# A change to a kernel

A Trainium2 kernel in raw Bass. Each change is traced through the code before it is run; then its result is given, and at the end why.

## The inputs

From the reference program:

~~~python
kernel_name = 'mk_cond_seq_d4_seqx_r8_fd9f0c'
~~~

The reference program's inputs, by name, type and shape:

~~~text
x: float32 [32, 32, 128]
condB_theta: float32 [32]
condB_phi: float32 [32]
itok_B_34_63: int32 [32]
fside_Bx16xSxS_0: float32 [32, 16, 32, 32]
itok_B_0_15: int32 [32]
condB_gatescore: float32 [32]
mask_Bx1xSxS_bk0: bool [32, 1, 32, 32]
L1_cond_W_ada: float32 [128, 256]
L1_cond_b_ada: float32 [256]
L1_cond_Wq: float32 [128, 128]
L1_cond_bq: float32 [128]
L1_cond_Wk: float32 [128, 128]
L1_cond_bk: float32 [128]
L1_cond_Wv: float32 [128, 128]
L1_cond_bv: float32 [128]
L1_cond_Wo: float32 [128, 128]
L1_cond_bo: float32 [128]
L1_cond_W1: float32 [128, 512]
L1_cond_b1: float32 [512]
L1_cond_W2: float32 [512, 128]
L1_cond_b2: float32 [128]
L1_cond_g2: float32 [128]
L1_cond_beta2: float32 [128]
L2_cond_down_W: float32 [32, 128]
L2_cond_down_b: float32 [32]
L2_cond_up_W: float32 [128, 32]
L2_cond_up_b: float32 [128]
L2_cond_expert_W: float32 [16, 32, 32]
L2_cond_expert_b: float32 [16, 32]
L2_cond_domain_emb: float32 [16, 32]
L2_cond_ln_gamma: float32 [128]
L2_cond_ln_beta: float32 [128]
L3_cond_Wq: float32 [128, 128]
L3_cond_bq: float32 [128]
L3_cond_Wk: float32 [128, 128]
L3_cond_bk: float32 [128]
L3_cond_Wv: float32 [128, 128]
L3_cond_bv: float32 [128]
L3_cond_Wo: float32 [128, 128]
L3_cond_bo: float32 [128]
L3_cond_W1: float32 [128, 512]
L3_cond_b1: float32 [512]
L3_cond_W2: float32 [512, 128]
L3_cond_b2: float32 [128]
L3_cond_gamma1: float32 [128]
L3_cond_beta1: float32 [128]
L3_cond_gamma2: float32 [128]
L3_cond_beta2: float32 [128]
~~~

## The kernel

This version passes the check below. Parts that the changes do not touch are left out, as marked.

~~~python
from contextlib import ExitStack
import numpy as np
import concourse.bass as bass
from concourse import mybir
F32 = mybir.dt.float32
BF16 = mybir.dt.bfloat16
I32 = mybir.dt.int32
U8 = mybir.dt.uint8
ALU = mybir.AluOpType
ACT = mybir.ActivationFunctionType
AX = mybir.AxisListType
B, S, D, F, H = 32, 32, 128, 512, 16
DH = D // H
P = 128
CHUNKS = 4
HB = B // CHUNKS
TOK = HB * S
TILES = TOK // P
TB = P // S
G = D // 32
J = 32 // DH
FC = F // P
A, E = 32, 16
EPS = 1e-5
MASKED = -1e30
MAGIC = 12582912.0
TWO_PI_HI = 6.28125
TWO_PI_LO = 2 * np.pi - TWO_PI_HI
PI_BELOW = 3.1415925
NSTAT = 6
LAYER_STEPS = ["transposes_in", "features_in", "project_qk", "residual_in", "spread_k", "copy_q", "scores",
               "softmax", "subtract", "project_v", "exps", "spread_v", "transpose_probs", "context",
               "recip", "normalise", "attn_out", "middle", "rstd_mid", "norm_mid", "residual_mid", "transposes_mid",
               "features_mid", "ffn_in", "gelu", "ffn_out", "after_ffn"]
ADAPTER_STEPS = ["adapter_transposes", "adapter_residual", "adapter_features", "adapter_down",
                 "adapter_gelu", "adapter_expert", "adapter_bias", "adapter_up", "adapter_out",
                 "adapter_rstd", "adapter_norm", "rstd_in3", "norm_in3"]
STEPS = [(name, 1) for name in ["rotate", "rstd_in1", "modulate", "scale_mask"] + LAYER_STEPS] \
    + [(name, 2) for name in ADAPTER_STEPS] + [(name, 3) for name in LAYER_STEPS]
TURNS = (
# ... lines 41 to 44 left out
COLS = {}
# ... lines 46 to 50 left out
NCOLS = sum(w for _, w in COLS.values())
ROWS = ["ada_scale", "ada_shift", "bo1", "b21", "up_b", "ln_g", "ln_b", "bo3", "b23"]
CONSTS = {}
# ... lines 54 to 58 left out
NCONSTS = sum(w for _, w in CONSTS.values())
# ... lines 60 to 62 left out
    def put(name, value):
        at, width = CONSTS[name]
        c[:, at:at + width] = value
# ... lines 66 to 78 left out
def cond_seq(nc, x, fside, mask, cols, rows, consts, w_ada, w1, w3, experts, up_wT, scalars, steps,
             domains, out):
    with ExitStack() as ctx:
        def sb(name, shape, dt=F32):
            return ctx.enter_context(nc.sbuf_tensor(name, shape, dt))
        def sem(name):
            return ctx.enter_context(nc.semaphore(name))
# ... lines 86 to 96 left out
        def col(name):
            at, width = COLS[name]
            return cols_sb[:, at:at + width]
        def row(name):
            return rows_sb[:, ROWS.index(name), :]
        def const(name, rows_=P):
            at, width = CONSTS[name]
            return const_sb[0:rows_, at:at + width]
        ident = const("ident")
        wq, wk, wv, wo, wf1, wf2 = ({} for _ in range(6))
        for layer in (1, 3):
# ... lines 108 to 117 left out
        emb = sb("emb", [P, P])
        ada_seq = sb("ada_seq", [P, 2 * D])
        of_token = sb("of_token", [P, B, S])
        hot = sb("hot", [E + 1, 6, B])
        wselT = sb("wselT", [A, B, A])
        ebias = sb("ebias", [A, B])
        bo_all = sb("bo_all", [P, 2, D])
        half_pow = sb("half_pow", [P, TILES])
        mask_b = sb("mask_b", [P, B, S], BF16)
        ident_b = sb("ident_b", [P, P], BF16)
        causal_b = sb("causal_b", [P, S], BF16)
        def each(name, shape, dt=F32):
            return [sb(f"{name}_{c}", shape, dt) for c in range(CHUNKS)]
        xin = each("xin", [P, TILES, D])
        xrot = each("xrot", [P, TILES, D])
        res = each("res", [P, TILES, D])
        res_b = each("res_b", [P, TILES, D])
        mid = each("mid", [P, TILES, D])
        mid_b = each("mid_b", [P, TILES, D])
        post = each("post", [P, TILES, D])
        post_b = each("post_b", [P, TILES, D])
        norm = each("norm", [P, TILES, D])
        stats = each("stats", [P, TILES, NSTAT])
        mv = each("mv", [P, TILES, 2])
        rstd = each("rstd", [P, TILES])
        feat = each("feat", [P, TOK])
        qT = each("qT", [P, TOK])
        ks = each("ks", [P, J, HB, S])
        vs = each("vs", [P, HB, J, 32])
        bias = sb("bias", [P, B, J, S])
        sc = each("sc", [P, HB, J, S])
        peak = each("peak", [P, HB, J])
        pt = each("pt", [P, HB, J, S])
        rsum = each("rsum", [P, TOK])
        ctxT = each("ctxT", [P, TOK])
        act = [k[:, :, :, :].rearrange("p j b s -> p (j b s)").rearrange("p (c n) -> p c n", c=FC) for k in ks]
        hid = [t[0:A, :] for t in ctxT]
        hid2 = [t[0:A, :] for t in rsum]
        ps = [ctx.enter_context(nc.psum_tensor(f"ps_{c}", [P, 4 * TOK], F32)) for c in range(CHUNKS)]
        def slot(c, i, width=TOK):
            return ps[c][:, i * TOK:i * TOK + width]
        def slot_tiles(c, i):
            return slot(c, i).rearrange("p (t n) -> p t n", t=TILES)
        (consts_in, cols_in, ada_rows_in, rows_in, wada_in, small_in, steps_in, up_in, expert_in,
         mask_in, out_done) = (
            sem(n) for n in ("consts_in", "cols_in", "ada_rows_in", "rows_in", "wada_in", "small_in",
                             "steps_in", "up_in", "expert_in", "mask_in", "out_done"))
        w_in = {1: sem("w1_in"), 3: sem("w3_in")}
        x_in = [sem("x_in_0"), sem("x_in_rest")]
        bias_in = [sem(f"bias_in_{c}") for c in range(CHUNKS)]
        (pool_setup, angles_set, sin_set, rot_spread, rot_set, emb_angle, emb_silu, emb_set,
         dve_steps, hot_set, sel_made, sel_set, bo_made, bo_set, small_set, seq_made) = (
            sem(n) for n in ("pool_setup", "angles_set", "sin_set", "rot_spread", "rot_set", "emb_angle",
                             "emb_silu", "emb_set", "dve_steps", "hot_set", "sel_made",
                             "sel_set", "bo_made", "bo_set", "small_set", "seq_made"))
        def per_chunk(name):
            return [sem(f"{name}_{c}") for c in range(CHUNKS)]
        (mask_scaled, ada_made, modulated, transposed, feat_ready, stats_done, scale_made, normed, projected,
         k_spread, q_copied, v_spread, scored, softmax_steps, subtracted, exped, prob_T, ctx_made,
         recip_made, ctx_ready, tokens_made, mid_ready, res_b_ready, mid_b_ready, ffn1_made, ffn_act, post_ready,
         adapter_made, down_act, adapter_steps) = (
            per_chunk(n) for n in ("mask_scaled", "ada_made", "modulated", "transposed", "feat_ready", "stats_done",
                                   "scale_made", "normed", "projected", "k_spread", "q_copied", "v_spread", "scored",
                                   "softmax_steps", "subtracted", "exped", "prob_T", "ctx_made", "recip_made",
                                   "ctx_ready", "tokens_made", "mid_ready", "res_b_ready", "mid_b_ready",
                                   "ffn1_made", "ffn_act", "post_ready", "adapter_made", "down_act",
                                   "adapter_steps"))
        def upto(layer, count, each_layer):
            return (layer // 2) * each_layer + count
        TRANSPOSE = {"in1": 1, "mid1": 2, "adapter": 3, "in3": 4, "mid3": 5}
        PRODUCT = {"attn1": 1, "ffn1": 2, "up": 3, "attn3": 4, "ffn3": 5}
        NORM = {"in1": 0, "mid1": 1, "adapter": 2, "in3": 3, "mid3": 4}
        NORMED = {"mid1": 1, "in3": 2, "mid3": 3}
        MIDDLE = {"mid1": 1, "adapter": 2, "mid3": 3}
        STAT_STEPS = 2 * TILES
        SCALE_STEPS = 2
        def rows_of(tensor, c, b0=0, b1=HB):
            return tensor[c][:, b0:b1].rearrange("p b j s -> p (b j) s")
        def score_rows(c, b0=0, b1=HB):
            return ps[c][:, b0 * P:b1 * P].rearrange("p (n s) -> p n s", s=S)
        def peaks(c, b0=0, b1=HB):
            return peak[c][:, b0:b1, :].rearrange("p b j -> p (b j)").unsqueeze(2)\
                .to_broadcast([P, (b1 - b0) * J, S])
        LAST = CHUNKS - 1
        experts_ps, ebias_ps = ps[LAST][0:A, 0:A * B], ps[LAST][A:2 * A, 0:B]
        seq_ps = slot(2, 0)
        rot_ps, bo1_ps, bo3_ps = slot(1, 2, B // TB * 9), slot(1, 3, D), slot(0, 1, D)
        BANK = HB // 2
        SOFTMAX_STEPS = {1: 5, 3: 4}
        def run_steps(parts):
            done = [0] * CHUNKS
            for c in map(int, TURNS):
                name, layer = STEPS[done[c]]
                done[c] += 1
                if name in parts:
                    parts[name](layer, c)
        block = ctx.enter_context(nc.Block())
        @block.sync
        def _(sp):
            sp.dma_start(scalar_sb[:, :, :], scalars).then_inc(small_in, 16)
            sp.dma_start(const_sb[:, :], consts).then_inc(consts_in, 16)
# ... lines 219 to 222 left out
            sp.dma_start(cols_sb[:, :], cols).then_inc(cols_in, 16)
            sp.dma_start(w_sb[1][:, :], w1).then_inc(w_in[1], 16)
            sp.dma_start(rows_sb[:, 2:, :], rows[2:, :].partition_broadcast(P)).then_inc(rows_in, 16)
            for c in range(1, CHUNKS):
                sp.dma_start(xin[c][:, :, :], x[:, c * TILES:(c + 1) * TILES, :]).then_inc(x_in[1], 16)
            for g in range(G):
                sp.dma_start(mask_u8[g * S:(g + 1) * S, :, :], mask).then_inc(mask_in, 16)
            for c in range(CHUNKS):
                b0, b1 = c * HB, (c + 1) * HB
                sp.dma_start(bias[:, b0:b1], fside[:, b0:b1]).then_inc(bias_in[c], 16)
            sp.dma_start(w_sb[3][:, :], w3).then_inc(w_in[3], 16)
            for c in range(CHUNKS):
                sp.wait_ge(post_ready[c], 2 + TILES)
                dst = out.rearrange("(u b) s d -> (b s) u d", b=TB)[:, c * TILES:(c + 1) * TILES, :]
                sp.dma_start(dst, post[c][:, :, :]).then_inc(out_done, 16)
            sp.wait_ge(out_done, 16 * CHUNKS)
        @block.gpsimd
        def _(pool):
            pool.memset(half_pow[:, :], -0.5).then_inc(pool_setup, 1)
            pool.memset(emb[:, B:P], 0.0).then_inc(pool_setup, 1)
            pool.wait_ge(consts_in, 16)
            pool.tensor_copy(of_token[:, :, :],
                             ident[:, 0:B].unsqueeze(2).to_broadcast([P, B, S])).then_inc(pool_setup, 1)
            def norm_scale(which, c):
                pool.wait_ge(stats_done[c], (NORM[which] + 1) * STAT_STEPS)
                pool.tensor_scalar(rstd[c][:, :], mv[c][:, :, 1], EPS, 1.0, ALU.add, ALU.mult).then_inc(scale_made[c], 1)
                pool.wait_ge(scale_made[c], SCALE_STEPS * NORM[which] + 1)
                pool.tensor_tensor(rstd[c][:, :], rstd[c][:, :], half_pow[:, :], ALU.pow).then_inc(scale_made[c], 1)
            def scale_mask(c):
                b0, b1 = c * HB, (c + 1) * HB
                pool.wait_ge(mask_in, 16 * G)
                pool.memset(vs[c][:, :, :, :], 0.0).then_inc(mask_scaled[c], 1)
                pool.tensor_scalar(mask_b[:, b0:b1, :], mask_u8[:, b0:b1, :], MASKED, None,
                                   ALU.mult).then_inc(mask_scaled[c], 1)
            def add_row(dst, src, what):
                return pool.tensor_tensor(dst, src, what.unsqueeze(1).to_broadcast([P, TILES, D]), ALU.add)
            def residual_in(layer, c):
                pool.wait_ge(bo_set, layer // 2 + 1)
                if layer == 1:
                    pool.wait_ge(modulated[c], 4 + 2 * TILES)
                else:
                    pool.wait_ge(adapter_steps[c], 1 + 2 * TILES)
                add_row(res_b[c][:, :, :], res[c][:, :, :], bo_all[:, layer // 2, :]).then_inc(res_b_ready[c], 1)
            def residual_mid(layer, c):
                pool.wait_ge(mid_ready[c], MIDDLE[f"mid{layer}"])
                pool.wait_ge(rows_in, 16)
                add_row(mid_b[c][:, :, :], mid[c][:, :, :], row(f"b2{layer}")).then_inc(mid_b_ready[c], 1)
                if layer == 3:
                    t0 = c * TILES
                    gate = rot[:, t0:t0 + TILES, 8:9].to_broadcast([P, TILES, D])
                    for n, (what, op) in enumerate([(res[c][:, :, :], ALU.subtract), (gate, ALU.mult),
                                                    (res[c][:, :, :], ALU.add)]):
                        pool.wait_ge(mid_b_ready[c], upto(3, n + 1, 1))
                        pool.tensor_tensor(mid_b[c][:, :, :], mid_b[c][:, :, :], what,
                                           op).then_inc(mid_b_ready[c], 1)
            def subtract(layer, c):
                if layer == 1:
                    pool.wait_ge(softmax_steps[c], 4)
                    pool.tensor_tensor(rows_of(sc, c, BANK), rows_of(sc, c, BANK), peaks(c, BANK),
                                       ALU.subtract).then_inc(subtracted[c], 1)
            def adapter_residual(c):
                pool.wait_ge(post_ready[c], 1)
                add_row(post_b[c][:, :, :], post[c][:, :, :], row("up_b")).then_inc(post_ready[c], 1)
            run_steps({
                "rstd_in1": lambda layer, c: norm_scale("in1", c), "scale_mask": lambda layer, c: scale_mask(c),
                "residual_in": residual_in, "subtract": subtract,
                "rstd_mid": lambda layer, c: norm_scale(f"mid{layer}", c), "residual_mid": residual_mid,
                "adapter_residual": lambda layer, c: adapter_residual(c),
                "adapter_rstd": lambda layer, c: norm_scale("adapter", c),
                "rstd_in3": lambda layer, c: norm_scale("in3", c)})
        @block.scalar
        def _(sca):
# ... lines 295 to 304 left out
            sca.dma_start(expert_sb[E:E + 1, 0:A * A].rearrange("p (o a) -> p o a", o=A),
                          consts[0:A, at:at + A].unsqueeze(0)).then_inc(expert_in, 16)
            sca.dma_start(up_sb[:, :], up_wT).then_inc(up_in, 16)
            tables = ["silu"]
            def log_exp_tables():
                if tables[0] != "log_exp":
                    sca.preload_act_table_set("natural_log_exp_and_others")
                    tables[0] = "log_exp"
            log_exp_tables()
            def take_experts():
                sca.wait_ge(sel_made, 1)
                sca.copy(wselT[:, :, :].rearrange("a b o -> a o b"),
                         experts_ps.rearrange("a (o b) -> a o b", b=B)).then_inc(sel_set, 1)
                sca.copy(ebias[:, :], ebias_ps).then_inc(sel_set, 1)
            def features(which, c, at_slot, affine=None):
                sca.wait_ge(transposed[c], TRANSPOSE[which])
                sca.wait_ge(cols_in, 16)
                if affine:
                    ins = sca.activation(feat[c][:, :], slot(c, at_slot), ACT.Identity, scale=col(affine[0]),
                                         bias=col(affine[1]))
                else:
                    ins = sca.activation(feat[c][:, :], slot(c, at_slot), ACT.Copy)
                ins.then_inc(feat_ready[c], 1)
            def features_in(layer, c):
                features(f"in{layer}", c, 3, ("gin3", "bin3") if layer == 3 else None)
            def features_mid(layer, c):
                features(f"mid{layer}", c, 0, (f"g{layer}", f"beta{layer}"))
            def copy_q(layer, c):
                sca.wait_ge(cols_in, 16)
                sca.wait_ge(projected[c], upto(layer, 2, 3))
                sca.activation(qT[c][:, :], slot(c, 0), ACT.Identity, bias=col(f"bq{layer}")).then_inc(q_copied[c], 1)
            def spread_v(layer, c):
                sca.wait_ge(projected[c], upto(layer, 3, 3))
                sca.wait_ge(mask_scaled[c], 1)
                for g in range(G):
                    src = slot(c, 1)[g * 32:(g + 1) * 32, :].rearrange("p (n d) -> p n d", d=DH)
                    dst = vs[c][g * 32:(g + 1) * 32].rearrange("p b j f -> p (b j) f")
                    sca.copy(dst[:, :, g * DH:(g + 1) * DH], src).then_inc(v_spread[c], 1)
            def exps(layer, c):
                sca.wait_ge(softmax_steps[c], upto(layer, SOFTMAX_STEPS[layer], SOFTMAX_STEPS[1]))
                if layer == 1:
                    sca.wait_ge(subtracted[c], 1)
                log_exp_tables()
                sca.activation(rows_of(sc, c), rows_of(sc, c), ACT.Exp).then_inc(exped[c], 1)
            def recip(layer, c):
                sca.wait_ge(ctx_made[c], upto(layer, 1, 2))
                log_exp_tables()
                sca.activation(rsum[c][:, :], slot(c, 2), ACT.Ln).then_inc(recip_made[c], 1)
                sca.wait_ge(recip_made[c], upto(layer, 1, 2))
                sca.activation(rsum[c][:, :], rsum[c][:, :], ACT.Exp, scale=-1.0).then_inc(recip_made[c], 1)
            def gelu(layer, c):
                func = ACT.Gelu_apprx_sigmoid if layer == 1 else ACT.Gelu
                tables[0] = "gelu"
                for i in range(FC):
                    sca.wait_ge(ffn1_made[c], upto(layer, 2 * (i // 2) + 2, FC))
                    sca.activation(act[c][:, i, :], slot(c, i), func,
                                   bias=col(f"b1{layer}")[:, i:i + 1]).then_inc(ffn_act[c], 1)
            def adapter_gelu(c):
                sca.wait_ge(adapter_made[c], 1)
                tables[0] = "gelu"
                sca.activation(hid[c], slot(c, 0)[0:A, :], ACT.Gelu,
                               bias=col("down_b")[0:A, :]).then_inc(down_act[c], 1)
            run_steps({
                "rotate": lambda layer, c: take_experts() if c == LAST else None,
                "features_in": features_in, "copy_q": copy_q, "spread_v": spread_v, "exps": exps, "recip": recip,
                "features_mid": features_mid, "gelu": gelu,
                "adapter_features": lambda layer, c: features("adapter", c, 3),
                "adapter_gelu": lambda layer, c: adapter_gelu(c)})
        @block.tensor
        def _(pe):
            def transpose_tiles(src, c, at_slot, tile_ready=None):
                for t in range(TILES):
                    if tile_ready:
                        pe.wait_ge(tile_ready[0], tile_ready[1] + t)
                    last = pe.transpose(slot(c, at_slot)[:, t * P:(t + 1) * P], src[c][:, t, :], ident)
                last.then_inc(transposed[c], 1)
            pe.wait_ge(consts_in, 16)
            pe.wait_ge(sin_set, 1)
            pe.matmul(rot_ps, const("to_tokens", TB),
                      rot4[:, :, :].rearrange("p t c -> p (t c)"), start=True, stop=True).then_inc(rot_spread, 1)
            def choose_experts():
                pe.wait_ge(expert_in, 48)
                pe.wait_ge(hot_set, 1)
                for o in range(A):
                    pe.matmul(experts_ps[:, o * B:(o + 1) * B], expert_sb[:, o * A:(o + 1) * A],
                              hot[:, 5, :], start=True, stop=True)
                pe.matmul(ebias_ps, expert_sb[0:E, A * A:A * A + A], hot[0:E, 5, :], start=True,
                          stop=False)
                pe.matmul(ebias_ps, expert_sb[0:E, A * A + A:A * A + 2 * A], hot[0:E, 1, :],
                          start=False, stop=True).then_inc(sel_made, 1)
            pe.wait_ge(wada_in, 16)
# ... lines 396 to 398 left out
            def bv_out(layer, where):
                pe.wait_ge(w_in[layer], 16)
                pe.matmul(where, col(f"bv{layer}").to_broadcast([P, P]), wo[layer], start=True,
                          stop=True).then_inc(bo_made, 1)
            def ada(c):
# ... lines 404 to 416 left out
            def transposes_in(layer, c):
                if layer == 1:
                    if c == 1:
                        pe.wait_ge(bo_set, 1)
                    transpose_tiles(res, c, 3, (modulated[c], 4 + TILES + 1))
                else:
                    transpose_tiles(norm, c, 3, (normed[c], (NORMED["in3"] - 1) * TILES + 1))
            def project_qk(layer, c):
                pe.wait_ge(feat_ready[c], TRANSPOSE[f"in{layer}"])
                for i, w in ((2, wk[layer]), (0, wq[layer])):
                    pe.matmul(slot(c, i), w, feat[c][:, :], start=True, stop=True).then_inc(projected[c], 1)
            def project_v(layer, c):
                pe.wait_ge(softmax_steps[c], 2 if layer == 1 else upto(3, SOFTMAX_STEPS[3], SOFTMAX_STEPS[1]))
                for b in range(HB):
                    for g in range(G):
                        last = pe.matmul(slot(c, 1)[g * 32:(g + 1) * 32, b * 32:(b + 1) * 32],
                                         feat[c][:, b * S:(b + 1) * S], wv[layer][:, g * 32:(g + 1) * 32],
                                         start=True, stop=True)
                last.then_inc(projected[c], 1)
            def scores(layer, c):
# ... lines 437 to 441 left out
                for b0 in range(0, HB, BANK):
                    if layer == 1:
                        at = c * HB + b0
                        masks = mask_b[:, at:at + BANK, :].unsqueeze(2).to_broadcast([P, BANK, J, S])
                    else:
                        masks = causal_b[:, :].unsqueeze(1).to_broadcast([P, BANK * J, S])
                    pe.matmul(ps[c][:, b0 * P:(b0 + BANK) * P], ident_b[:, :], masks, start=True, stop=False)
                    for b in range(b0, b0 + BANK):
# ... lines 450 to 454 left out
            def context(layer, c):
                pe.wait_ge(prob_T[c], upto(layer, 1, 1))
                pe.wait_ge(v_spread[c], upto(layer, J, J))
                for j in range(J):
                    last = pe.matmul(slot(c, 2)[32 * j:32 * j + 32, :], const("ones_diag"), pt[c][:, :, j, :],
                                     start=True, stop=True)
                last.then_inc(ctx_made[c], 1)
                for b in range(HB):
                    for j in range(J):
                        last = pe.matmul(slot(c, 0)[32 * j:32 * j + 32, b * S:(b + 1) * S],
                                         vs[c][:, b, j, :], pt[c][:, b, j, :], start=True, stop=True)
                last.then_inc(ctx_made[c], 1)
            def attn_out(layer, c):
                pe.wait_ge(ctx_ready[c], upto(layer, 1, 1))
                for t in range(TILES):
                    last = pe.matmul(slot(c, 3)[:, t * D:(t + 1) * D], ctxT[c][:, t * P:(t + 1) * P], wo[layer],
                                     start=True, stop=True)
                last.then_inc(tokens_made[c], 1)
            def transposes_mid(layer, c):
                transpose_tiles(norm, c, 0, (normed[c], (NORMED[f"mid{layer}"] - 1) * TILES + 1))
            def ffn_in(layer, c):
                pe.wait_ge(feat_ready[c], TRANSPOSE[f"mid{layer}"])
                for i in range(FC):
                    pe.matmul(slot(c, i), wf1[layer][:, i * P:(i + 1) * P], feat[c][:, :], start=True,
                              stop=True).then_inc(ffn1_made[c], 1)
            def ffn_out(layer, c):
                for t in range(TILES):
                    for i in range(FC):
                        if t == 0:
                            pe.wait_ge(ffn_act[c], upto(layer, max(i + 1, 2), FC))
                        last = pe.matmul(slot(c, 0)[:, t * D:(t + 1) * D], act[c][:, i, t * P:(t + 1) * P],
                                         wf2[layer][:, i, :], start=(i == 0), stop=(i == FC - 1))
                last.then_inc(tokens_made[c], 1)
            def adapter_transposes(c):
                pe.wait_ge(post_ready[c], 1)
                transpose_tiles(post, c, 3)
                if c == 0:
                    bv_out(3, bo3_ps)
            def adapter_down(c):
                pe.wait_ge(feat_ready[c], TRANSPOSE["adapter"])
                pe.matmul(slot(c, 0)[0:A, :], col("down_wT"), feat[c][:, :], start=True, stop=True)\
                    .then_inc(adapter_made[c], 1)
            def adapter_expert(c):
                pe.wait_ge(down_act[c], 1)
                for b in range(HB):
                    last = pe.matmul(slot(c, 2)[0:A, b * S:(b + 1) * S], wselT[:, c * HB + b, :],
                                     hid[c][:, b * S:(b + 1) * S], start=True, stop=True)
                last.then_inc(adapter_made[c], 1)
            def adapter_up(c):
                pe.wait_ge(adapter_steps[c], 1)
                pe.wait_ge(up_in, 16)
                for t in range(TILES):
                    last = pe.matmul(slot(c, 0)[:, t * D:(t + 1) * D], hid2[c][:, t * P:(t + 1) * P], up_sb[:, :],
                                     start=True, stop=True)
                last.then_inc(tokens_made[c], 1)
            run_steps({
                "rotate": lambda layer, c: choose_experts() if c == LAST else None,
                "rstd_in1": lambda layer, c: ada(c), "transposes_in": transposes_in, "project_qk": project_qk,
                "scores": scores, "project_v": project_v, "context": context,
                "attn_out": attn_out, "transposes_mid": transposes_mid, "ffn_in": ffn_in, "ffn_out": ffn_out,
                "adapter_transposes": lambda layer, c: adapter_transposes(c),
                "adapter_down": lambda layer, c: adapter_down(c),
                "adapter_expert": lambda layer, c: adapter_expert(c),
                "adapter_up": lambda layer, c: adapter_up(c)})
        @block.vector
        def _(dve):
            linked = [0]
            def link(ins):
                linked[0] += 1
                ins.then_inc(dve_steps, 1)
                dve.wait_ge(dve_steps, linked[0])
            def reduce_angle(a, t, turns, phase):
                link(dve.tensor_scalar(t, a, 1 / (2 * np.pi), turns, ALU.mult, ALU.add))
                link(dve.tensor_scalar(t, t, MAGIC, None, ALU.add))
                link(dve.tensor_scalar(t, t, -MAGIC, None, ALU.add))
                link(dve.scalar_tensor_tensor(a, t, -TWO_PI_HI, a, ALU.mult, ALU.add))
                link(dve.scalar_tensor_tensor(a, t, -float(TWO_PI_LO), a, ALU.mult, ALU.add))
                link(dve.tensor_scalar(a, a, phase, PI_BELOW, ALU.add, ALU.min))
                return dve.tensor_scalar(a, a, -PI_BELOW, None, ALU.max)
            dve.wait_ge(small_in, 16)
            link(dve.tensor_copy(rot4[:, :, 8], scalar_sb[:, 2, :]))
            for which in range(2):
                src = scalar_sb[:, which, :]
                for i in (0, 1):
                    dve.tensor_scalar(angle[:, :, 2 * which + i], src, float(np.pi / 2), None, ALU.add)
                dve.tensor_copy(angle[:, :, 4 + 2 * which], src)
                last = dve.tensor_scalar(angle[:, :, 5 + 2 * which], src, -1.0, None, ALU.mult)
            link(last)
            reduce_angle(angle[:, :, :], turn[:, :, :], 0.0, 0.0).then_inc(angles_set, 1)
            dve.wait_ge(consts_in, 16)
            dve.wait_ge(steps_in, 16)
            link(dve.tensor_copy(emb_t[:, :], steps_sb[:, :]))
            link(dve.tensor_scalar(emb_e[:, :], emb_t[:, :], 40.0, const("freq"), ALU.mult, ALU.mult))
            reduce_angle(emb_e[:, :], emb_t[:, :], const("turns"), const("phase")).then_inc(emb_angle, 1)
            dve.wait_ge(rot_spread, 1)
            dve.tensor_copy(rot[:, :, :].rearrange("p t c -> p (t c)"), rot_ps).then_inc(rot_set, 1)
            def one_hot_domains():
                dve.wait_ge(expert_in, 48)
                link(dve.tensor_copy(hot[:, 0, :], domain_sb[:, :]))
                link(dve.tensor_scalar(hot[:, 2, :], hot[:, 0, :], 0.0, float(E - 1), ALU.max, ALU.min))
                dve.tensor_tensor(hot[:, 3, :], hot[:, 0, :], hot[:, 2, :], ALU.is_equal)
                link(dve.tensor_scalar(hot[:, 1, :], hot[:, 2, :], const("expert_no", E + 1), None, ALU.is_equal))
                link(dve.scalar_tensor_tensor(hot[:, 4, :], hot[:, 1, :], const("row_e", E + 1), hot[:, 3, :],
                                              ALU.subtract, ALU.mult))
                dve.tensor_scalar(hot[:, 5, :], hot[:, 4, :], const("row_e", E + 1), None,
                                  ALU.add).then_inc(hot_set, 1)
            def small_operands():
                dve.tensor_copy(causal_b[:, :], const("causal"))
                dve.tensor_copy(ident_b[:, :], ident).then_inc(small_set, 1)
            def norm_stats(which, c, src, tile_ready=None):
                n = NORM[which] * STAT_STEPS
                for t in range(TILES):
                    if tile_ready:
                        dve.wait_ge(tile_ready[0], tile_ready[1] + t)
                    dve.bn_stats(stats[c][:, t, :], src[c][:, t, :]).then_inc(stats_done[c], 1)
                for t in range(TILES):
                    dve.wait_ge(stats_done[c], n + t + 1)
                    dve.bn_aggr(mv[c][:, t, :], stats[c][:, t, :]).then_inc(stats_done[c], 1)
            def norm_apply(which, c, src):
                dve.wait_ge(scale_made[c], SCALE_STEPS * (NORM[which] + 1))
                for t in range(TILES):
                    dve.scalar_tensor_tensor(norm[c][:, t, :], src[c][:, t, :], mv[c][:, t, 0:1],
                                             rstd[c][:, t:t + 1].to_broadcast([P, D]), ALU.subtract,
                                             ALU.mult).then_inc(normed[c], 1)
            def rotate(c):
                dve.wait_ge(x_in[min(c, 1)], 16 if c == 0 else 16 * (CHUNKS - 1))
                dve.wait_ge(rot_set, 1)
                t0 = c * TILES
                x4 = xin[c][:, :, :].rearrange("p t (i f) -> p t i f", f=4)
                x5 = xin[c][:, :, :].rearrange("p t (i a f) -> p t i a f", a=2, f=2)
                sin_part = norm[c][:, :, :].rearrange("p t (i a f) -> p t i a f", a=2, f=2)
                s4 = rot[:, t0:t0 + TILES, 4:8].rearrange("p t (a f) -> p t a f", f=2)
                for i in range(2):
                    dve.tensor_tensor(sin_part[:, :, :, :, i], x5[:, :, :, :, 1 - i],
                                      s4[:, :, :, i].unsqueeze(2).to_broadcast([P, TILES, D // 4, 2]),
                                      ALU.mult).then_inc(modulated[c], 1)
                dve.tensor_tensor(xrot[c][:, :, :].rearrange("p t (i f) -> p t i f", f=4), x4,
                                  rot[:, t0:t0 + TILES, 0:4].unsqueeze(2).to_broadcast([P, TILES, D // 4, 4]),
                                  ALU.mult).then_inc(modulated[c], 1)
                if c == 0:
                    dve.wait_ge(ada_rows_in, 16)
                    link(dve.tensor_scalar(row("ada_scale"), row("ada_scale"), 1.0, None, ALU.add))
                    dve.wait_ge(seq_made, 1)
                    dve.tensor_tensor(ada_seq[:, :], seq_ps, rows_sb[:, 0:2, :].rearrange("p r n -> p (r n)"),
                                      ALU.add).then_inc(emb_set, 1)
                dve.wait_ge(modulated[c], 3)
                dve.tensor_tensor(xrot[c][:, :, :], xrot[c][:, :, :], norm[c][:, :, :],
                                  ALU.add).then_inc(modulated[c], 1)
                dve.wait_ge(modulated[c], 4)
                norm_stats("in1", c, xrot)
                if c == 0:
                    small_operands()
            def modulate(c):
                dve.wait_ge(ada_made[c], 1)
                dve.wait_ge(scale_made[c], SCALE_STEPS * (NORM["in1"] + 1))
                ada = ps[c][:, 0:2 * TOK].rearrange("p (t r n) -> p t r n", t=TILES, r=2)
                for t in range(TILES):
                    dve.scalar_tensor_tensor(norm[c][:, t, :], xrot[c][:, t, :], mv[c][:, t, 0:1],
                                             ada[:, t, 0, :], ALU.subtract, ALU.mult).then_inc(modulated[c], 1)
                for t in range(TILES):
                    dve.wait_ge(modulated[c], 4 + t + 1)
                    dve.scalar_tensor_tensor(res[c][:, t, :], norm[c][:, t, :], rstd[c][:, t:t + 1],
                                             ada[:, t, 1, :], ALU.mult, ALU.add).then_inc(modulated[c], 1)
                if c == 0:
                    dve.wait_ge(bo_made, 1)
                    dve.wait_ge(rows_in, 16)
                    dve.tensor_tensor(bo_all[:, 0, :], bo1_ps, row("bo1"), ALU.add).then_inc(bo_set, 1)
            def spread_k(layer, c):
                dve.wait_ge(projected[c], upto(layer, 1, 3))
                dve.wait_ge(cols_in, 16)
                dve.scalar_tensor_tensor(ks[c][:, :, :, :].rearrange("p j b s -> p j (b s)"),
                                         slot(c, 2).unsqueeze(1).to_broadcast([P, J, TOK]), col(f"bk{layer}"),
                                         const("kspread").unsqueeze(2).to_broadcast([P, J, TOK]), ALU.add,
                                         ALU.mult).then_inc(k_spread[c], 1)
                if layer == 1 and c == 0:
                    one_hot_domains()
            def softmax(layer, c):
                banks = [(0, BANK), (BANK, HB)]
                src = [score_rows(c, *bank) for bank in banks]
                dst = [rows_of(sc, c, *bank) for bank in banks]
                if layer == 1:
                    dve.wait_ge(bias_in[c], 16)
                    for i, (b0, b1) in enumerate(banks):
                        dve.wait_ge(scored[c], i + 1)
                        dve.tensor_tensor(dst[i], src[i],
                                          bias[:, c * HB + b0:c * HB + b1].rearrange("p b j s -> p (b j) s"),
                                          ALU.add).then_inc(softmax_steps[c], 1)
                for i, (b0, b1) in enumerate(banks):
# ... lines 643 to 645 left out
                        dve.wait_ge(scored[c], upto(3, i + 1, 2))
                    dve.tensor_reduce(peak[c][:, b0:b1, :].rearrange("p b j -> p (b j)"),
                                      dst[i] if layer == 1 else src[i], AX.X, ALU.max).then_inc(softmax_steps[c], 1)
                if layer == 1:
                    dve.wait_ge(softmax_steps[c], 3)
                    dve.tensor_tensor(dst[0], dst[0], peaks(c, *banks[0]), ALU.subtract).then_inc(softmax_steps[c], 1)
                else:
                    for i, bank in enumerate(banks):
                        dve.wait_ge(softmax_steps[c], upto(3, i + 1, SOFTMAX_STEPS[1]))
                        dve.tensor_tensor(dst[i], src[i], peaks(c, *bank), ALU.subtract).then_inc(softmax_steps[c], 1)
            def transpose_probs(layer, c):
                dve.wait_ge(exped[c], upto(layer, 1, 1))
                dve.transpose(pt[c][:, :, :, :].rearrange("p b j s -> p (b j s)"),
                              sc[c][:, :, :, :].rearrange("p b j s -> p (b j s)")).then_inc(prob_T[c], 1)
            def normalise(layer, c):
                dve.wait_ge(ctx_made[c], upto(layer, 2, 2))
                dve.wait_ge(recip_made[c], upto(layer, 2, 2))
                dve.tensor_tensor(ctxT[c][:, :], slot(c, 0), rsum[c][:, :], ALU.mult).then_inc(ctx_ready[c], 1)
            def middle(layer, c):
                dve.wait_ge(tokens_made[c], PRODUCT[f"attn{layer}"])
                dve.wait_ge(res_b_ready[c], upto(layer, 1, 1))
                dve.tensor_tensor(mid[c][:, :, :], slot_tiles(c, 3), res_b[c][:, :, :],
                                  ALU.add).then_inc(mid_ready[c], 1)
                dve.wait_ge(mid_ready[c], MIDDLE[f"mid{layer}"])
                norm_stats(f"mid{layer}", c, mid)
            def norm_mid(layer, c):
                norm_apply(f"mid{layer}", c, mid)
            def after_ffn(layer, c):
                dve.wait_ge(tokens_made[c], PRODUCT[f"ffn{layer}"])
                if layer == 1:
                    dve.wait_ge(mid_b_ready[c], 1)
                    dve.tensor_tensor(post[c][:, :, :], slot_tiles(c, 0), mid_b[c][:, :, :],
                                      ALU.add).then_inc(post_ready[c], 1)
                else:
                    dve.wait_ge(mid_b_ready[c], upto(3, 4, 1))
                    for t in range(TILES):
                        dve.scalar_tensor_tensor(post[c][:, t, :], slot_tiles(c, 0)[:, t, :],
                                                 rot[:, c * TILES + t, 8:9], mid_b[c][:, t, :], ALU.mult,
                                                 ALU.add).then_inc(post_ready[c], 1)
            def adapter_bias(c):
                dve.wait_ge(adapter_made[c], 2)
                if c == 0:
                    dve.wait_ge(bo_made, 2)
                    dve.tensor_tensor(bo_all[:, 1, :], bo3_ps, row("bo3"), ALU.add).then_inc(bo_set, 1)
                dve.tensor_tensor(hid2[c].rearrange("a (b s) -> a b s", b=HB),
                                  slot(c, 2)[0:A, :].rearrange("a (b s) -> a b s", b=HB),
                                  ebias[:, c * HB:(c + 1) * HB].unsqueeze(2).to_broadcast([A, HB, S]),
                                  ALU.add).then_inc(adapter_steps[c], 1)
            def adapter_out(c):
                dve.wait_ge(tokens_made[c], PRODUCT["up"])
                dve.wait_ge(post_ready[c], 2)
                dve.tensor_tensor(mid[c][:, :, :], slot_tiles(c, 0), post_b[c][:, :, :],
                                  ALU.add).then_inc(mid_ready[c], 1)
                dve.wait_ge(mid_ready[c], MIDDLE["adapter"])
                norm_stats("adapter", c, mid)
            def adapter_norm(c):
                dve.wait_ge(scale_made[c], SCALE_STEPS * (NORM["adapter"] + 1))
                for t in range(TILES):
                    dve.scalar_tensor_tensor(norm[c][:, t, :], mid[c][:, t, :], mv[c][:, t, 0:1], row("ln_g"),
                                             ALU.subtract, ALU.mult).then_inc(adapter_steps[c], 1)
                for t in range(TILES):
                    dve.wait_ge(adapter_steps[c], 1 + t + 1)
                    dve.scalar_tensor_tensor(res[c][:, t, :], norm[c][:, t, :], rstd[c][:, t:t + 1],
                                             row("ln_b"), ALU.mult, ALU.add).then_inc(adapter_steps[c], 1)
                norm_stats("in3", c, res, (adapter_steps[c], 1 + TILES + 1))
            def norm_in3(c):
                norm_apply("in3", c, res)
            run_steps({
                "rotate": lambda layer, c: rotate(c), "modulate": lambda layer, c: modulate(c),
                "spread_k": spread_k, "softmax": softmax, "transpose_probs": transpose_probs,
                "normalise": normalise, "middle": middle, "norm_mid": norm_mid, "after_ffn": after_ffn,
                "adapter_bias": lambda layer, c: adapter_bias(c), "adapter_out": lambda layer, c: adapter_out(c),
                "adapter_norm": lambda layer, c: adapter_norm(c), "norm_in3": lambda layer, c: norm_in3(c)})
def kernel(**inputs):
    import concourse.bacc as bacc
    from concourse.bass_utils import run_bass_kernel_spmd as run
    a = {name: np.asarray(value) for name, value in inputs.items()}
    def layer(prefix):
        heads_swapped = a[prefix + "Wo"].reshape(G, J, DH, D).transpose(1, 0, 2, 3).reshape(D, D)
        parts = [a[prefix + n] for n in ("Wq", "Wk", "Wv")] + [heads_swapped, a[prefix + "W1"]]
        w2 = a[prefix + "W2"].reshape(FC, P, D).transpose(1, 0, 2).reshape(P, FC * D)
        return np.concatenate(parts + [w2], axis=1)
    def column(name):
        v = a[name].reshape(-1, P if a[name].size >= P else a[name].size)
        if name.endswith("bv"):
            v = v.reshape(G, J, DH).transpose(1, 0, 2).reshape(1, D)
        return np.pad(v, ((0, 0), (0, P - v.shape[1]))).T
    l1, l2, l3 = "L1_cond_", "L2_cond_", "L3_cond_"
    column_names = [l1 + n for n in ("bq", "bk", "bv", "g2", "beta2", "b1")] + \
        [l3 + n for n in ("bq", "bk", "bv", "gamma1", "beta1", "gamma2", "beta2", "b1")] + [l2 + "down_b"]
    row_names = [l1 + "b_ada", l1 + "bo", l1 + "b2", l2 + "up_b", l2 + "ln_gamma", l2 + "ln_beta",
                 l3 + "bo", l3 + "b2"]
    per_tile = (B // TB, TB)
    arrays = {
        "x": a["x"].reshape(B // TB, P, D).transpose(1, 0, 2),
        "fside": a["fside_Bx16xSxS_0"].reshape(B, G, J, S, S).transpose(1, 3, 0, 2, 4).reshape(P, B, J, S),
        "mask": a["mask_Bx1xSxS_bk0"].reshape(B, S, S).transpose(1, 0, 2),
        "cols": np.concatenate([column(n) for n in column_names] + [a[l2 + "down_W"].T], axis=1),
        "rows": np.concatenate([a[n] for n in row_names]).reshape(len(ROWS), D),
        "consts": shape_constants(),
        "w_ada": a[l1 + "W_ada"],
        "w1": layer(l1),
        "w3": layer(l3),
        "experts": np.concatenate([a[l2 + "expert_W"].reshape(E, A * A), a[l2 + "expert_b"],
                                   a[l2 + "domain_emb"]], axis=1),
        "up_wT": a[l2 + "up_W"].T,
        "scalars": np.stack([a[n].reshape(per_tile).T for n in ("condB_theta", "condB_phi", "condB_gatescore")],
                            axis=1),
        "steps": a["itok_B_34_63"],
        "domains": a["itok_B_0_15"],
    }
    arrays = {name: np.ascontiguousarray(v) for name, v in arrays.items()}
    nc = bacc.Bacc("TRN2", target_bir_lowering=False, num_devices=1)
    args = [nc.dram_tensor(f"in_{name}", v.shape, mybir.dt.from_np(v.dtype), kind="ExternalInput").ap()
            for name, v in arrays.items()]
    out = nc.dram_tensor("out", (B, S, D), F32, kind="ExternalOutput").ap()
    cond_seq(nc, *args, out)
    r = run(nc, [{f"in_{name}": v for name, v in arrays.items()}], core_ids=[0])
    return r.results[0]["out"]
~~~

## The check

Each version is built for the chip and then run in the instruction-level simulator with its race detector on. The run must end, and the outputs must be finite and agree with the reference within bounds. A version can fail by a data race, a semaphore race, a deadlock, NaN or inf, wrong values, a read of memory that it has not written, or a refusal by the build. The simulator fills memory that was never written with NaN and refuses most reads of bytes that still belong to an earlier tile.

## Change 1, to the kernel above

~~~diff
--- before.py
+++ after.py
@@ -140,6 +140,7 @@
         stats = each("stats", [P, TILES, NSTAT])
         mv = each("mv", [P, TILES, 2])
         rstd = each("rstd", [P, TILES])
+        shift = each("shift", [P, TILES])
         feat = each("feat", [P, TOK])
         qT = each("qT", [P, TOK])
         ks = each("ks", [P, J, HB, S])
@@ -190,7 +191,7 @@
         NORMED = {"mid1": 1, "in3": 2, "mid3": 3}
         MIDDLE = {"mid1": 1, "adapter": 2, "mid3": 3}
         STAT_STEPS = 2 * TILES
-        SCALE_STEPS = 2
+        SCALES = {"in1": 0, "mid1": 2, "adapter": 4 + TILES, "in3": 6 + TILES, "mid3": 8 + 2 * TILES}
         def rows_of(tensor, c, b0=0, b1=HB):
             return tensor[c][:, b0:b1].rearrange("p b j s -> p (b j) s")
         def score_rows(c, b0=0, b1=HB):
@@ -245,9 +246,15 @@
                              ident[:, 0:B].unsqueeze(2).to_broadcast([P, B, S])).then_inc(pool_setup, 1)
             def norm_scale(which, c):
                 pool.wait_ge(stats_done[c], (NORM[which] + 1) * STAT_STEPS)
+                n = SCALES[which]
                 pool.tensor_scalar(rstd[c][:, :], mv[c][:, :, 1], EPS, 1.0, ALU.add, ALU.mult).then_inc(scale_made[c], 1)
-                pool.wait_ge(scale_made[c], SCALE_STEPS * NORM[which] + 1)
+                pool.wait_ge(scale_made[c], n + 1)
                 pool.tensor_tensor(rstd[c][:, :], rstd[c][:, :], half_pow[:, :], ALU.pow).then_inc(scale_made[c], 1)
+                if which in NORMED:
+                    pool.wait_ge(scale_made[c], n + 2)
+                    for t in range(TILES):
+                        pool.tensor_scalar(shift[c][:, t:t + 1], mv[c][:, t, 0:1], rstd[c][:, t:t + 1], -1.0, ALU.mult,
+                                           ALU.mult).then_inc(scale_made[c], 1)
             def scale_mask(c):
                 b0, b1 = c * HB, (c + 1) * HB
                 pool.wait_ge(mask_in, 16 * G)
@@ -327,6 +334,15 @@
                 ins.then_inc(feat_ready[c], 1)
             def features_in(layer, c):
                 features(f"in{layer}", c, 3, ("gin3", "bin3") if layer == 3 else None)
+            def norm_apply(which, c, src):
+                for t in range(TILES):
+                    sca.wait_ge(scale_made[c], SCALES[which] + 2 + t + 1)
+                    sca.activation(norm[c][:, t, :], src[c][:, t, :], ACT.Identity, scale=rstd[c][:, t:t + 1],
+                                   bias=shift[c][:, t:t + 1]).then_inc(normed[c], 1)
+            def norm_mid(layer, c):
+                norm_apply(f"mid{layer}", c, mid)
+            def norm_in3(c):
+                norm_apply("in3", c, res)
             def features_mid(layer, c):
                 features(f"mid{layer}", c, 0, (f"g{layer}", f"beta{layer}"))
             def copy_q(layer, c):
@@ -367,7 +383,7 @@
             run_steps({
                 "rotate": lambda layer, c: take_experts() if c == LAST else None,
                 "features_in": features_in, "copy_q": copy_q, "spread_v": spread_v, "exps": exps, "recip": recip,
-                "features_mid": features_mid, "gelu": gelu,
+                "norm_mid": norm_mid, "norm_in3": lambda layer, c: norm_in3(c), "features_mid": features_mid, "gelu": gelu,
                 "adapter_features": lambda layer, c: features("adapter", c, 3),
                 "adapter_gelu": lambda layer, c: adapter_gelu(c)})
         @block.tensor
@@ -570,12 +586,6 @@
                 for t in range(TILES):
                     dve.wait_ge(stats_done[c], n + t + 1)
                     dve.bn_aggr(mv[c][:, t, :], stats[c][:, t, :]).then_inc(stats_done[c], 1)
-            def norm_apply(which, c, src):
-                dve.wait_ge(scale_made[c], SCALE_STEPS * (NORM[which] + 1))
-                for t in range(TILES):
-                    dve.scalar_tensor_tensor(norm[c][:, t, :], src[c][:, t, :], mv[c][:, t, 0:1],
-                                             rstd[c][:, t:t + 1].to_broadcast([P, D]), ALU.subtract,
-                                             ALU.mult).then_inc(normed[c], 1)
             def rotate(c):
                 dve.wait_ge(x_in[min(c, 1)], 16 if c == 0 else 16 * (CHUNKS - 1))
                 dve.wait_ge(rot_set, 1)
@@ -606,7 +616,7 @@
                     small_operands()
             def modulate(c):
                 dve.wait_ge(ada_made[c], 1)
-                dve.wait_ge(scale_made[c], SCALE_STEPS * (NORM["in1"] + 1))
+                dve.wait_ge(scale_made[c], SCALES["in1"] + 2)
                 ada = ps[c][:, 0:2 * TOK].rearrange("p (t r n) -> p t r n", t=TILES, r=2)
                 for t in range(TILES):
                     dve.scalar_tensor_tensor(norm[c][:, t, :], xrot[c][:, t, :], mv[c][:, t, 0:1],
@@ -668,8 +678,6 @@
                                   ALU.add).then_inc(mid_ready[c], 1)
                 dve.wait_ge(mid_ready[c], MIDDLE[f"mid{layer}"])
                 norm_stats(f"mid{layer}", c, mid)
-            def norm_mid(layer, c):
-                norm_apply(f"mid{layer}", c, mid)
             def after_ffn(layer, c):
                 dve.wait_ge(tokens_made[c], PRODUCT[f"ffn{layer}"])
                 if layer == 1:
@@ -699,7 +707,7 @@
                 dve.wait_ge(mid_ready[c], MIDDLE["adapter"])
                 norm_stats("adapter", c, mid)
             def adapter_norm(c):
-                dve.wait_ge(scale_made[c], SCALE_STEPS * (NORM["adapter"] + 1))
+                dve.wait_ge(scale_made[c], SCALES["adapter"] + 2)
                 for t in range(TILES):
                     dve.scalar_tensor_tensor(norm[c][:, t, :], mid[c][:, t, :], mv[c][:, t, 0:1], row("ln_g"),
                                              ALU.subtract, ALU.mult).then_inc(adapter_steps[c], 1)
@@ -708,14 +716,12 @@
                     dve.scalar_tensor_tensor(res[c][:, t, :], norm[c][:, t, :], rstd[c][:, t:t + 1],
                                              row("ln_b"), ALU.mult, ALU.add).then_inc(adapter_steps[c], 1)
                 norm_stats("in3", c, res, (adapter_steps[c], 1 + TILES + 1))
-            def norm_in3(c):
-                norm_apply("in3", c, res)
             run_steps({
                 "rotate": lambda layer, c: rotate(c), "modulate": lambda layer, c: modulate(c),
                 "spread_k": spread_k, "softmax": softmax, "transpose_probs": transpose_probs,
-                "normalise": normalise, "middle": middle, "norm_mid": norm_mid, "after_ffn": after_ffn,
+                "normalise": normalise, "middle": middle, "after_ffn": after_ffn,
                 "adapter_bias": lambda layer, c: adapter_bias(c), "adapter_out": lambda layer, c: adapter_out(c),
-                "adapter_norm": lambda layer, c: adapter_norm(c), "norm_in3": lambda layer, c: norm_in3(c)})
+                "adapter_norm": lambda layer, c: adapter_norm(c)})
 def kernel(**inputs):
     import concourse.bacc as bacc
     from concourse.bass_utils import run_bass_kernel_spmd as run
~~~

### Trace

1. The hunks, in order.
- New SBUF tensors `shift_0..3`, `[P, TILES]` fp32.
- `SCALE_STEPS = 2` is replaced by the `SCALES` table of bases for `scale_made[c]`.
- Pool `norm_scale`: base `n`, then, for names in `NORMED`, a wait on `n + 2` and TILES `tensor_scalar` writes of `shift`.
- ScalarE gains `norm_apply`, `norm_mid` and `norm_in3`: they read `mid` or `res`, `rstd` and `shift`, write `norm`, and increment `normed[c]`.
- The ScalarE step table gains both names.
- VectorE loses `norm_apply`, its two wrappers and its two table entries. `modulate` and `adapter_norm` wait by `SCALES`.

2. Constants. HB = 32/4 = 8, TOK = 256, TILES = 2. So `SCALES` is in1 0, mid1 2, adapter 6, in3 8, mid3 12.

3. Counts on `scale_made[c]`. Pool runs in1: 1, 2; in1 is not in `NORMED`. mid1, n=2: 3, 4, then shifts at 5, 6. adapter, n=6: 7, 8, no shift. in3, n=8: 9, 10, shifts 11, 12. mid3, n=12: 13, 14, shifts 15, 16. Each base equals the total before it. `modulate` waits for 2, `adapter_norm` for 8, and ScalarE for 5 and 6, 11 and 12, 15 and 16. All are exact. Only Pool increments this semaphore, in its own order, so no other increment can meet a wait.

4. Counts on `normed[c]`. ScalarE adds 2 per call: mid1 1, 2; in3 3, 4; mid3 5, 6. PE waits `(NORMED[...] - 1) * TILES + 1 + t`: 1 and 2, 3 and 4, 5 and 6. All producers of `normed` are now on ScalarE, since VectorE's block is gone. No mixed increments.

5. Is the Pool chain itself ordered? `shift` reads `rstd`, written by the pow with increment n+2, and `pool.wait_ge(scale_made[c], n + 2)` stands between. The Trainium skill's GPSIMD reference warns that consecutive Pool instructions do not order the cores against each other; here the wait is present, and every access keeps to its own partitions. The two shift writes touch different columns. `mv` was final when `stats_done` reached `(NORM+1)*4`: mid1 at 8, in3 at 16, mid3 at 20.

6. Are the new operands legal? Pool `tensor_scalar`: input `mv[c][:, t, 0:1]` and output `shift[c][:, t:t+1]` are both `[P, 1]` fp32 in SBUF, with one pointer scalar and one immediate. No PSUM is touched. ScalarE: scale and bias are `[P,1]` fp32 SBUF operands, the form `features` already uses through `col(...)`; the Trainium skill's ScalarE page gives `func(scale * in + bias)` with per-partition pointers. Input and output are `[128, 128]` in SBUF. Identity is a cheap function found in every table set, and the code tracks only `log_exp` against `gelu`, so `tables[0]` stays truthful.

7. Is the arithmetic equal? shift = mean * rstd * -1, and norm = rstd*x - mean*rstd = (x - mean)*rstd. Rounding differs only in fp32 last places. `rstd` already holds (var+EPS)^-0.5 at n+2. The sign and the tile index match.

8. Are the inputs of ScalarE finished? For mid: VectorE writes `mid`, waits `mid_ready`, runs `bn_stats`, which increments `stats_done`; Pool waits on that and ScalarE waits on Pool. For in3: `res` tile t is awaited through `adapter_steps` 4+t before its `bn_stats`, and both tiles precede count 16 of `stats_done`. So tile 1 of `res` is complete before even t=0 on ScalarE. Closed by `tile_ready[1] + t`.

9. Does ScalarE overwrite `norm` while someone reads it? At mid1, the earlier readers are `modulate`'s second loop on VectorE. Its completion is carried by `modulated[c]` 7 and 8, which PE awaits in `transposes_in` before the attention that leads to `middle`. At in3, the reader is `adapter_norm`'s second loop, completed through `adapter_steps` 4 and 5, awaited before `bn_stats`. At mid3, the readers are PE's transposes of in3; `transposed` precedes `feat_ready`, `projected` and all of layer 3. In the other direction, VectorE's `adapter_norm` writes `norm` after PE's mid1 transposes, which waited for ScalarE's two writes and precede `tokens_made`. Ordered.

10. Who overwrites ScalarE's other inputs? `rstd` is rewritten by Pool at adapter after `stats_done` 12, whose chain runs back through `adapter_up`, the first feed-forward, PE's wait on `normed` 2, and thus ScalarE's completed reads. `shift` is next written at in3, later still. `mv` is rewritten by `bn_aggr` at adapter: Pool's shift reads were completed at count 6, which ScalarE awaited before `normed` 2. From in3 to mid3 the same chain runs through `normed` 4. `mid` is rewritten in `adapter_out` after `tokens_made` 3, behind `normed` 2. Between adapter and in3, `rstd` readers are VectorE's, done by `adapter_steps` 5.

11. Did the removed VectorE block order anything else? It held only the `scale_made` wait. After `norm_mid`, the chunk's next VectorE step is `after_ffn`, which waits on `tokens_made`, and PE gets there only past `normed`. PSUM slot 0, written by `transposes_mid`, was last read by `normalise`, whose `ctx_ready` PE awaited in `attn_out`. Slots 2 and 3 form the other 2 KiB bank, and `middle`'s read of slot 3 finished before `stats_done`. No bank conflict arises.

12. Can ScalarE now block a cycle? Pool, ScalarE, PE and VectorE walk the same `TURNS`. `norm_mid` comes directly after `rstd_mid`, and `norm_in3` after `rstd_in3`, for the same chunk. The new ScalarE wait needs only steps earlier in that order. `take_experts` at `rotate` of chunk 3 needs `hot_set` from `spread_k` of chunk 0; PE has that same need at the same turn, and no norm step of chunk 0 needs a later turn. The string of `TURNS` is left out, but this argument depends only on its being shared. The lambda for `norm_in3` takes both arguments; `norm_mid` has the two-argument form.

13. Leftovers. No printed line still uses `SCALE_STEPS`; the lines left out of `ada`, `scores` and `softmax` cannot be checked for it. `shift` adds 8 bytes per partition per chunk, a small growth. No printed tensor has the name `shift_c`.

14. Weighing. The riskiest new access is ScalarE's write of `norm[c]` at in3, after VectorE's `adapter_norm` read it; it is closed by the `adapter_steps` waits inside `norm_stats("in3", ...)` and the `stats_done` to `scale_made` chain. Counts, lifetimes, operands and order all hold, so the forecast is a pass.

Verdict before the run: it passes the check (chance of passing: 93 in 100).

### Result

The version passed the check. It also gave the right result on a Trainium2 chip.

## Why change 1 passed

A near version failed with a data race:

~~~text
RaceCondition: Single-core race (core 0)
WRITE(mv_0) without proper synchronization with prior op READ(mv_0) which is Pool instruction #65, but this WRITE is only synchronized with Pool instructions through #64.
Prior Instruction I-197 :  PL TensorScalarPtr wait:S[scale_made_0]>=10 out=[dt.float32@shift_0_set:[[2, 128], [1, 1]]] in=[dt.float32@mv_0_set:[[4, 128], [1, 1]], dt.float32@rstd_0_set:[[2, 128], [1, 1]], -1] op0=AluOpType.mult reverse0=False op1=AluOpType.mult reverse1=False apply_transpose=False is_tensor_scalar_addr=False is_scalar_tensor_tensor=False is_tensor_tensor_scan=False negate_second_output=False  update:S[scale_made_0]++1
[cut]
~~~

From that version to this one (the hunks that bear on the fault; 2 others are left out):

~~~diff
--- before.py
+++ after.py
@@ -192,5 +192,5 @@
         MIDDLE = {"mid1": 1, "adapter": 2, "mid3": 3}
         STAT_STEPS = 2 * TILES
-        SCALE_STEPS = 2 + TILES
+        SCALES = {"in1": 0, "mid1": 2, "adapter": 4 + TILES, "in3": 6 + TILES, "mid3": 8 + 2 * TILES}
         def rows_of(tensor, c, b0=0, b1=HB):
             return tensor[c][:, b0:b1].rearrange("p b j s -> p (b j) s")
@@ -247,12 +247,13 @@
             def norm_scale(which, c):
                 pool.wait_ge(stats_done[c], (NORM[which] + 1) * STAT_STEPS)
-                n = SCALE_STEPS * NORM[which]
+                n = SCALES[which]
                 pool.tensor_scalar(rstd[c][:, :], mv[c][:, :, 1], EPS, 1.0, ALU.add, ALU.mult).then_inc(scale_made[c], 1)
                 pool.wait_ge(scale_made[c], n + 1)
                 pool.tensor_tensor(rstd[c][:, :], rstd[c][:, :], half_pow[:, :], ALU.pow).then_inc(scale_made[c], 1)
-                pool.wait_ge(scale_made[c], n + 2)
-                for t in range(TILES):
-                    pool.tensor_scalar(shift[c][:, t:t + 1], mv[c][:, t, 0:1], rstd[c][:, t:t + 1], -1.0, ALU.mult,
-                                       ALU.mult).then_inc(scale_made[c], 1)
+                if which in NORMED:
+                    pool.wait_ge(scale_made[c], n + 2)
+                    for t in range(TILES):
+                        pool.tensor_scalar(shift[c][:, t:t + 1], mv[c][:, t, 0:1], rstd[c][:, t:t + 1], -1.0, ALU.mult,
+                                           ALU.mult).then_inc(scale_made[c], 1)
             def scale_mask(c):
                 b0, b1 = c * HB, (c + 1) * HB
@@ -707,5 +708,5 @@
                 norm_stats("adapter", c, mid)
             def adapter_norm(c):
-                dve.wait_ge(scale_made[c], SCALE_STEPS * NORM["adapter"] + 2)
+                dve.wait_ge(scale_made[c], SCALES["adapter"] + 2)
                 for t in range(TILES):
                     dve.scalar_tensor_tensor(norm[c][:, t, :], mid[c][:, t, :], mv[c][:, t, 0:1], row("ln_g"),
~~~

The place most easily broken is the reuse of `mv` between the adapter norm and the in3 norm. VectorE's `bn_aggr` for in3 rewrites `mv[c]` at the end of `adapter_norm`, and the only Pool progress that VectorE awaits in that function before it is `scale_made[c]`.

In this version `if which in NORMED:` gives the adapter norm no shift. Pool makes only increments 7 and 8 there: its one read of `mv` is the `tensor_scalar` behind 7, and `dve.wait_ge(scale_made[c], SCALES["adapter"] + 2)` waits for 8. The shifts that remain, at 5 and 6, 11 and 12, 15 and 16, are awaited by ScalarE before `normed`, and later rewrites of `mv` lie behind that chain.

The near version made shifts for every norm, with base 4 * 2 = 8 at the adapter. VectorE waited for 10, while the shift reads signalled 11 and 12 and nobody awaited them there. The message names this pair: Pool instruction #65, I-197, with `wait:S[scale_made_0]>=10`, reads `mv_0`, while the write is ordered only through #64. The write is likely the in3 `bn_aggr`, since the message does not print it.

The deciding rule, shown by the message and the code, is that a wait covers reads only up to the increment it names.

The trace in hindsight. The forecast was right. Step 3 decided it, with "adapter, n=6: 7, 8, no shift" and the wait for 8. Step 10 is incomplete: for `mv` it follows the rewrites at adapter and from in3 to mid3, but between adapter and in3 only `rstd`, so the pair that failed nearby was never named. Step 12 leans on the left-out `TURNS`, and step 13 leaves unseen lines open. The pass settles both doubts for this build: no cycle arose and no missing name stopped it.

To carry over. When an added helper instruction reads a reused buffer, check for each caller that the buffer's next writer is ordered after that instruction's read, directly or through a chain, especially for a caller whose result nobody consumes.
